# A change to a kernel

A Trainium2 kernel in raw Bass for eight cores. Each change is traced through the code before it is run; then its result is given, and at the end why.

## The inputs

From the reference program:

~~~python
kernel_name = 'mk_recurrent_d1_jaxref_2048_2f44d8'
def setup_inputs(seed: int = 0):
    np.random.seed(seed)
    _w = jnp.asarray
    def _L0_attn_setup():
        import jax, jax.numpy as jnp
        import numpy as np
        B, L, D, H = (2, 2048, 2048, 16)
        DH = D // H
        EPS = 1e-05
        def _delta_rule(q, k, v, beta):
            def step(S, inp):
                qt, kt, vt, bt = inp
                v_pred = jnp.einsum('bhk,bhkv->bhv', kt, S)
                delta = (vt - v_pred) * bt[..., None]
                S = S + kt[..., None] * delta[:, :, None, :]
                ot = jnp.einsum('bhk,bhkv->bhv', qt, S)
                return (S, ot)
            xs = (q.transpose(2, 0, 1, 3), k.transpose(2, 0, 1, 3), v.transpose(2, 0, 1, 3), beta.transpose(2, 0, 1))
            S0 = jnp.zeros(q.shape[:2] + (q.shape[-1], v.shape[-1]), q.dtype)
            _, o = jax.lax.scan(step, S0, xs)
            return o.transpose(1, 2, 0, 3)
        key = jax.random.key(seed)
        ks = jax.random.split(key, 6)
        s = 0.02
        return {'hidden_states': jax.random.normal(ks[0], (B, L, D), jnp.float32), 'Wq': jax.random.normal(ks[1], (D, D), jnp.float32) * s, 'Wk': jax.random.normal(ks[2], (D, D), jnp.float32) * s, 'Wv': jax.random.normal(ks[3], (D, D), jnp.float32) * s, 'Wb': jax.random.normal(ks[4], (D, H), jnp.float32) * s, 'o_norm_weight': jnp.ones((DH,), jnp.float32), 'Wo': jax.random.normal(ks[5], (D, D), jnp.float32) * s}
    _L0_attn_in = _L0_attn_setup()
    def _L0_ffn_setup():
        import jax, jax.numpy as jnp
        import numpy as np
        H = 2048
        E = 16
        K = 4
        I = 1408
        IS = 1408 * 2
        B, S = (1, 1024)
        key = jax.random.key(seed)
        ks = jax.random.split(key, 9)
        scale = 0.02
        return {'hidden_states': jax.random.normal(ks[0], (B, S, H), dtype=jnp.float32), 'gate_w': jax.random.normal(ks[1], (E, H), dtype=jnp.float32) * scale, 'w_gate': jax.random.normal(ks[2], (E, H, I), dtype=jnp.float32) * scale, 'w_up': jax.random.normal(ks[3], (E, H, I), dtype=jnp.float32) * scale, 'w_down': jax.random.normal(ks[4], (E, I, H), dtype=jnp.float32) * scale, 'sw_gate': jax.random.normal(ks[5], (H, IS), dtype=jnp.float32) * scale, 'sw_up': jax.random.normal(ks[6], (H, IS), dtype=jnp.float32) * scale, 'sw_down': jax.random.normal(ks[7], (IS, H), dtype=jnp.float32) * scale}
    _L0_ffn_in = _L0_ffn_setup()
    _d = {
        "L0_attn_hidden_states": _L0_attn_in["hidden_states"],
        "L0_attn_Wq": _L0_attn_in["Wq"],
        "L0_attn_Wk": _L0_attn_in["Wk"],
        "L0_attn_Wv": _L0_attn_in["Wv"],
        "L0_attn_Wb": _L0_attn_in["Wb"],
        "L0_attn_o_norm_weight": _L0_attn_in["o_norm_weight"],
        "L0_attn_Wo": _L0_attn_in["Wo"],
        "L0_ffn_gate_w": _L0_ffn_in["gate_w"],
        "L0_ffn_w_gate": _L0_ffn_in["w_gate"],
        "L0_ffn_w_up": _L0_ffn_in["w_up"],
        "L0_ffn_w_down": _L0_ffn_in["w_down"],
        "L0_ffn_sw_gate": _L0_ffn_in["sw_gate"],
        "L0_ffn_sw_up": _L0_ffn_in["sw_up"],
        "L0_ffn_sw_down": _L0_ffn_in["sw_down"],
    }
    _x0 = _d["L0_attn_hidden_states"]
    _d["L0_attn_hidden_states"] = jax.random.normal(jax.random.fold_in(jax.random.key(seed), 1), (4, 2048, 2048), dtype=_x0.dtype)
    del _x0
    return _d
~~~

## The kernel

This version passes the check below. Parts that the changes do not touch are left out, as marked.

~~~python
import numpy as np
import ml_dtypes
import concourse.bass as bass
import concourse.bacc as bacc
import concourse.mybir as mybir
from concourse.bass_utils import run_bass_kernel_spmd
from contextlib import ExitStack
F32 = mybir.dt.float32
BF16 = mybir.dt.bfloat16
U8 = mybir.dt.uint8
I32 = mybir.dt.int32
U32 = mybir.dt.uint32
# ... lines 13 to 15 left out
D = 2048
KC = 16
# ... lines 18 to 20 left out
NCH = 8
HG = 8
NE = 16
FI = 1408
NI = 11
FS = 2816
KB = 1024
NSH = 22
NT = 16
NIT = 2 * NT
# ... lines 31 to 33 left out
def build():
    nc = bacc.Bacc("TRN2", target_bir_lowering=False)
    dr = lambda name, shape, dt=F32, kind="ExternalInput": nc.dram_tensor(name, shape, dt, kind=kind).ap()
    x_own = dr("x_own", [TOK, D])
    x_pre = dr("x_pre", [TOK, D])
    wq = dr("wq", [H, 128, KC, 128])
    wkv_d = dr("wkv", [2, 4, 128, KC, 512])
    wbg_d = dr("wbg", [128, KC, 32])
    gam_d = dr("gam", [DH, 1])
    wo_d = dr("wo", [4, 128, H, 512])
    w_gate = dr("w_gate", [NE, NI, 128, KC, 128])
    w_up = dr("w_up", [NE, NI, 128, KC, 128])
    w_down = dr("w_down", [NE, HB, 128, NI, 512])
    sw_gate = dr("sw_gate", [NSH, 128, KC, 128])
    sw_up = dr("sw_up", [NSH, 128, KC, 128])
    sw_down = dr("sw_down", [HB, 2, 128, NI, 512])
    cst = dr("cst", [128, 5 * 128], BF16)
    fconst = dr("fconst", [128, 24], F32)
# ... lines 52 to 58 stand in the diff
    out_d = dr("out", [TOK, D], F32, kind="ExternalOutput")
    ctx = ExitStack()
    EN = ctx.enter_context
# ... lines 62 to 68 stand in the diff
        def cv(off_kb, dt, shape):
            n = int(np.prod(shape)) * (2 if dt == BF16 else 4)
            off = int(off_kb * KB)
            ap = ar[:, off:off + n].bitcast(dt)
            if len(shape) == 2:
                return ap.rearrange("p (a b) -> p a b", a=shape[0])
            if len(shape) == 3:
                return ap.rearrange("p (a b c) -> p a b c", a=shape[0], b=shape[1])
            if len(shape) == 4:
                return ap.rearrange("p (a b c d) -> p a b c d", a=shape[0], b=shape[1], c=shape[2])
            return ap
        wkv = [cv(16 * i, BF16, (KC, 512)) for i in range(5)]
# ... lines 81 to 89 left out
        MTG = [cv(156 + 4 * i, BF16, (HG, 2, 128)) for i in range(2)]
# ... lines 91 to 94 left out
        S = cv(172, F32, (HG, 128))
        Sbf = [cv(176 + 2 * i, BF16, (HG, 128)) for i in range(2)]
        oraw = cv(180, BF16, (HG, 128))
        ob = cv(182, BF16, (HG, 128))
        oTs = [cv(184 + 2 * i, BF16, (HG * 128,)) for i in range(2)]
# ... lines 100 to 106 stand in the diff
        xbuf = [cv(104 + 8 * i, F32, (D,)) for i in range(3)]
        xnrow = [cv(128 + 4 * i, BF16, (D,)) for i in range(2)]
        junk = cv(136, BF16, (D,))
        xnst = [cv(140 + 4 * i, BF16, (KC, 128)) for i in range(2)]
        fill = cv(148, I32, (512,))
        ebeta = cv(150, F32, (NT, NE))
        bscr = [cv(151 + i, F32, (NT * NE,)) for i in range(3)]
# ... lines 114 to 127 left out
        selc = cv(34.75, BF16, (NCH, NE))
        cum = cv(35, BF16, (NCH + 1, NE))
        oneh = cv(36, F32, (32, NE))
        prod = cv(38, F32, (32, NE))
        cntf = cv(40, F32, (NE,))
        tabs = cv(199, I32, (NE, NCH, 4))
        cnts = cv(201, I32, (NE, 12))
        tabrow = cv(201.75, I32, (32, 4))
        rowidx = cv(202.25, I32, (32,))
        a_sb = cv(0, BF16, (NI, TOK))
# ... lines 138 to 152 stand in the diff
        kss, kx, ky, kt_s, krs = (col(n, HG) for n in ("kss", "kx", "ky", "kt_s", "krs"))
        oss, ox, oy, ot_s, ors = (col(n, HG) for n in ("oss", "ox", "oy", "ot_s", "ors"))
        qe = [col("qe0", HG), col("qe1", HG)]
        PS = EN(nc.psum_tensor("PS", [128, 4096], F32)).ap()
        bank = [PS[:, b * 512:(b + 1) * 512] for b in range(8)]
# ... lines 158 to 167 left out
        consts_in = sem("consts_in")
        x_in = [sem("x_in%d" % i) for i in range(3)]
        ln_stat, ln_sq, ln_var, ln_y0, ln_xn, ln_tr, ln_evd, ln_eva = (sem(n) for n in (
            "ln_stat", "ln_sq", "ln_var", "ln_y0", "ln_xn", "ln_tr", "ln_evd", "ln_eva"))
        bg_mm, bg_ev, be_exp, be_dve, be_out = (sem(n) for n in ("bg_mm", "bg_ev", "be_exp", "be_dve", "be_out"))
        xt_st = [sem("xt_st0"), sem("xt_st1")]
        xn_st = [sem("xn_st0"), sem("xn_st1")]
        w_in = [sem("w_in%d" % i) for i in range(5)]
        wq_in = [sem("wq_in%d" % i) for i in range(3)]
        xt_in = [sem("xt_in%d" % i) for i in range(3)]
        qx_in = sem("qx_in")
        x_mm = [sem("x_mm0"), sem("x_mm1")]
        x_ev = [sem("x_ev0"), sem("x_ev1")]
        a_mm, sq_mm, mt_mm, g_mm, ks_mm, tr_mm, ku_mm = (sem(n) for n in ("a_mm", "sq_mm", "mt_mm", "g_mm", "ks_mm", "tr_mm", "ku_mm"))
        mask_ev, g1_ev, mev, mtev, gev, r_ev, u_ev, s_ev, sbf_ev = (sem(n) for n in (
            "mask_ev", "g1_ev", "mev", "mtev", "gev", "r_ev", "u_ev", "s_ev", "sbf_ev"))
        k_sq, k_x, k_sh, k_y0, k_nw, k_rs, kb_ev, v_sc = (sem(n) for n in (
            "k_sq", "k_x", "k_sh", "k_y0", "k_nw", "k_rs", "kb_ev", "v_sc"))
# ... lines 186 to 192 stand in the diff
        rt_dve, rt_d4, rt_exp, rt_cum, rt_pos, rt_rows, rt_cnt = (sem(n) for n in (
            "rt_dve", "rt_d4", "rt_exp", "rt_cum", "rt_pos", "rt_rows", "rt_cnt"))
        fill_set, fill_st, tab_sc, tab_in = sem("fill_set"), sem("fill_st"), sem("tab_sc"), sem("tab_in")
        g_in = [sem("g_in%d" % i) for i in range(5)]
        u_in = [sem("u_in%d" % i) for i in range(5)]
        dn_in = [sem("dn_in%d" % i) for i in range(3)]
        xnT_in = sem("xnT_in")
        xg_in = [sem("xg_in%d" % i) for i in range(NCH)]
        xt_mm, xt_act, xt_dve = sem("xt_mm"), sem("xt_act"), sem("xt_dve")
        gu_mm, silu_out, a_out, dn_mm, y_act, y_dve = (sem(n) for n in (
# ... lines 203 to 214 stand in the diff
        NOWN = lambda it: NCH * (it // NT) + it % NT - NCH
        NQ = lambda kind, it: NT * (it // NT) + 2 * (it % NT) + (1 if kind == "qb" else 0)
        def own(it):
            return 0 <= it < NIT and it % NT >= NCH
        def pre(it):
            return 0 <= it < NIT and it % NT < NCH
        def bank_uses():
            uses = []
            for it in range(-1, NIT + 1):
                n, c = it + 1, it - 1
                if n < NIT:
                    uses.append(("kl", n))
                if own(c):
                    uses.append(("ol", c))
                if n < NIT:
                    uses.append(("kh", n))
                if pre(it):
                    uses.append(("qa", it))
                if own(it):
                    uses.append(("pl", it))
                if own(c):
                    uses.append(("oh", c))
                if n < NIT:
                    uses.append(("vl", n))
                if pre(it):
                    uses.append(("qb", it))
                if own(it):
                    uses += [("ph", it), ("nq", it)]
                if n < NIT:
                    uses.append(("vh", n))
                if own(c):
                    uses.append(("ot", c))
                if n < NIT:
                    uses.append(("kt", n))
# ... lines 249 to 251 left out
        xbank = lambda kind, it: bank[use[kind, it] % 2]
# ... lines 253 to 256 left out
        def bank_read(e, kind, it):
            u = use[kind, it]
            e.wait_ge(x_ev[u % 2], u // 2 + 1)
# ... lines 260 to 371 left out
        def pe_nq(t, it):
            bank_free(t, "nq", it)
            t.wait_ge(qsq_ev, NOWN(it) + 1)
# ... lines 375 to 377 left out
        def pe_o(t, kind, c):
# ... lines 379 to 383 left out
            for h in range(4):
                dst = xbank(kind, c)[:, h * 128:(h + 1) * 128]
# ... lines 386 to 388 left out
        def pe_ot(t, c):
            bank_free(t, "ot", c)
            t.wait_ge(ob_ev, NOWN(c) + 1)
            for h in range(HG):
                ins = t.transpose(xbank("ot", c).bitcast(BF16)[:, h * 128:(h + 1) * 128], ob[:, h, :], ident)
            ins.then_inc(x_mm[use["ot", c] % 2], 1)
        def pe_iteration(t, it):
# ... lines 396 to 409 left out
            if own(c):
# ... lines 411 to 417 left out
            if pre(it):
                pe_q(t, "qa", it, 0)
            if own(it):
# ... lines 421 to 423 left out
            if own(c):
                pe_o(t, "oh", c)
            if pre(it):
                pe_q(t, "qa", it, 1)
# ... lines 428 to 433 left out
            if pre(it):
                pe_q(t, "qb", it, 0)
            if own(it):
# ... lines 437 to 439 left out
            if pre(it):
                pe_q(t, "qb", it, 1)
            if own(it):
                pe_nq(t, it)
            if nxt:
                pe_proj(t, "vh", n, 0)
# ... lines 446 to 449 left out
            if nxt:
                pe_proj(t, "vh", n, 1)
            if cur:
                pe_step(t, it, 6)
            if own(c):
# ... lines 455 to 457 left out
        def pe_wo(t):
            for b in range(2):
                t.wait_ge(x_ev[b], (N_USE + 1 - b) // 2)
            t.wait_ge(mev, 6 * NIT)
            t.wait_ge(u_ev, NIT)
            for nb in range(4):
# ... lines 464 to 475 stand in the diff
                        pe_route(t)
        def pe_route(t):
            t.wait_ge(rt_cum, 1)
            for tt in range(NCH):
                t.matmul(bank[7][:, tt * 16:(tt + 1) * 16], maskP, selc[:, tt, :], start=True, stop=False)
                t.matmul(bank[7][:, tt * 16:(tt + 1) * 16], ones, cum[:, tt, :], start=False, stop=True)
            t.matmul(bank[7][:, 128:144], ones, cum[:, NCH, :], start=True, stop=True).then_inc(rt_pos, 1)
        def pe_xt(t, e):
            f = (e - 1) % 2
            for q in range(NCH):
# ... lines 486 to 491 left out
                elif e:
                    t.wait_ge(a_out, NI * e - (1 if q < 2 else 0))
                for c in range(KC):
                    ins = t.transpose(pairB[(2 + q + 2 * f) % 4][:, c * 128:(c + 1) * 128],
                                      xg[q][:, c * 128:(c + 1) * 128], ident)
                ins.then_inc(xt_mm, 1)
        def pe_gu(t, e, i, n0, n1):
            f = e % 2
            n = NI * e + i
            sl, st = n % 5, (i + f) % 2
            t.wait_ge(g_in[sl], 16 * (n // 5 + 1))
            t.wait_ge(u_in[sl], 16 * (n // 5 + 1))
# ... lines 504 to 508 left out
            for w, kg in ((wgsl[sl], 0), (wusl[sl], 2)):
# ... lines 510 to 519 left out
            ins.then_inc(gu_mm, 1)
        def pe_down(t, e, wj):
            f = e % 2
            t.wait_ge(a_out, NI * (e + 1))
            for hb in range(HB):
                d = HB * e + hb
                t.wait_ge(dn_in[d % 3], 16 * (d // 3 + 1))
                for j in range(NCH):
                    if hb:
                        if j % 2 == 0:
                            t.wait_ge(y_act, 16 * e + 4 * (hb - 1) + j // 2 + 1)
                        else:
                            t.wait_ge(y_dve, 16 * e + 4 * (hb - 1) + j // 2 + 1)
                    elif e + 1 < NE:
                        if j in (0, 4):
                            t.wait_ge(xt_act, 4 * (e + 1) + 3 + j // 4)
                        if j in (2, 6):
                            t.wait_ge(xt_dve, 4 * (e + 1) + 3 + j // 4)
                    for ic in range(NI):
                        ins = t.matmul(bank[(4 + j + 4 * f) % 8].shape_from_register(wj[j]),
                                       a_sb[:, ic, j * 128:(j + 1) * 128],
# ... lines 541 to 562 stand in the diff
            t.wait_ge(xnT_in, 16)
            for i in range(NSH):
                pe_gu(t, NE, i, None, None)
            t.wait_ge(a_out, NI * NE + NSH)
            for hb in range(HB):
                for half in range(2):
                    d = HB * NE + 2 * hb + half
                    t.wait_ge(dn_in[d % 3], 16 * (d // 3 + 1))
                    for tt in range(NCH):
                        if hb and half == 0:
                            t.wait_ge(f_tot, NCH * (hb - 1) + tt + 1)
                        for ic in range(NI):
                            ins = t.matmul(bank[tt], a_sh[half][:, ic, tt * 128:(tt + 1) * 128], wdsl[d % 3][:, ic, :],
                                           start=(half == 0 and ic == 0), stop=(half == 1 and ic == NI - 1))
# ... lines 577 to 580 left out
        def pe_program(t):
# ... lines 582 to 588 left out
            for it in range(-1, NIT + 1):
# ... lines 590 to 592 left out
        def dv_ln_stat(v, r):
# ... lines 594 to 597 left out
            v.tensor_reduce(mean_c[:, m:m + 1], xbuf[x], AX.X, ALU.add).then_inc(ln_stat, 1)
            v.wait_ge(ln_stat, 8 * r + 1)
            v.tensor_scalar_mul(mean_c[:, m:m + 1], mean_c[:, m:m + 1], 1.0 / D).then_inc(ln_stat, 1)
            v.wait_ge(ln_stat, 8 * r + 2)
            v.scalar_tensor_tensor(var_c[:, m:m + 1], mean_c[:, m:m + 1], -1.0, mean_c[:, m:m + 1],
                                   ALU.mult, ALU.mult).then_inc(ln_stat, 1)
            v.wait_ge(ln_stat, 8 * r + 3)
            v.wait_ge(ln_sq, r + 1)
            v.scalar_tensor_tensor(var_c[:, m:m + 1], ssum_c[:, m:m + 1], 1.0 / D, var_c[:, m:m + 1],
                                   ALU.mult, ALU.add).then_inc(ln_stat, 1)
            v.wait_ge(ln_stat, 8 * r + 4)
            v.tensor_scalar(var_c[:, m:m + 1], var_c[:, m:m + 1], 1e-5, None, ALU.add).then_inc(ln_var, 1)
            v.wait_ge(ln_y0, r + 1)
            v.wait_ge(ln_var, r + 1)
            v.scalar_tensor_tensor(tmp_c[:, m:m + 1], var_c[:, m:m + 1], -0.5, rstd_c[:, m:m + 1],
                                   ALU.mult, ALU.mult).then_inc(ln_stat, 1)
            v.wait_ge(ln_stat, 8 * r + 5)
            v.tensor_tensor(tmp_c[:, m:m + 1], tmp_c[:, m:m + 1], rstd_c[:, m:m + 1], ALU.mult).then_inc(ln_stat, 1)
            v.wait_ge(ln_stat, 8 * r + 6)
            v.scalar_tensor_tensor(rstd_c[:, m:m + 1], tmp_c[:, m:m + 1], 1.5, rstd_c[:, m:m + 1],
                                   ALU.add, ALU.mult).then_inc(ln_stat, 1)
            v.wait_ge(ln_stat, 8 * r + 7)
            v.scalar_tensor_tensor(nmb_c[:, m:m + 1], mean_c[:, m:m + 1], -1.0, rstd_c[:, m:m + 1],
                                   ALU.mult, ALU.mult).then_inc(ln_stat, 1)
# ... lines 622 to 627 left out
        def dv_bg(v, r):
            v.wait_ge(bg_mm, r + 1)
            v.tensor_copy(blg[:, r, :], bank[4 + r % 2][:, 0:32]).then_inc(bg_ev, 1)
        def dv_beta(v):
            xx, yy, tt = bscr[0], bscr[1], bscr[2]
            v.wait_ge(be_exp, 1)
            v.tensor_scalar(xx, ebeta, 1.0, 1e30, ALU.add, ALU.min).then_inc(be_dve, 1)
# ... lines 635 to 637 left out
            v.tensor_scalar(yy.bitcast(I32), yy.bitcast(I32), -1, MAGIC, ALU.mult, ALU.add).then_inc(be_dve, 1)
            for k in range(3):
                v.wait_ge(be_dve, 3 * k + 3)
                v.scalar_tensor_tensor(tt, xx, -0.5, yy, ALU.mult, ALU.mult).then_inc(be_dve, 1)
                v.wait_ge(be_dve, 3 * k + 4)
                v.tensor_tensor(tt, tt, yy, ALU.mult).then_inc(be_dve, 1)
# ... lines 644 to 646 left out
        def dv_masks(v, it):
            v.wait_ge(a_mm, it + 1)
            v.tensor_tensor(Mb[0], Mps, bc(maskLn), ALU.mult).then_inc(mask_ev, 1)
            v.tensor_tensor(MTG[0][:, :, 0, :], Mps, bc(maskUn), ALU.mult).then_inc(mask_ev, 1)
            v.wait_ge(mask_ev, 2 * it + 2)
            v.tensor_tensor(MTG[1][:, :, 1, :], MTG[0][:, :, 0, :], bc(ident), ALU.add).then_inc(g1_ev, 1)
        def dv_state(v, c):
# ... lines 654 to 656 left out
            else:
                v.tensor_tensor(S, S, Gps, ALU.add).then_inc(s_ev, 1)
        def dv_g(v, it, j):
# ... lines 660 to 664 left out
            dst = Gf if j == 6 else MTG[(j + 1) % 2][:, :, 1, :]
            v.tensor_tensor(dst, Gps, MTG[j % 2][:, :, 1, :], ALU.add).then_inc(gev, 1)
        def dv_k_y0(v, n):
# ... lines 668 to 670 left out
            v.tensor_scalar(kx, kss, 1e-24, None, ALU.add).then_inc(k_x, 1)
# ... lines 672 to 674 left out
            v.tensor_scalar(ky.bitcast(I32), ky.bitcast(I32), -1, MAGIC, ALU.mult, ALU.add).then_inc(k_y0, 1)
        def dv_o_y0(v, c):
            no = NOWN(c)
            v.wait_ge(o_sq, 2 * no + 2)
            bank_read(v, "nq", c)
            if no:
                v.wait_ge(o_rs, no)
            v.scalar_tensor_tensor(ox, oss, 1.0 / DH, qe[c % 2], ALU.mult, ALU.add).then_inc(o_x, 1)
            v.wait_ge(o_x, no + 1)
            v.tensor_scalar(oy.bitcast(I32), ox.bitcast(I32), 1, None, ALU.logical_shift_right).then_inc(o_sh, 1)
            v.wait_ge(o_sh, no + 1)
            v.tensor_scalar(oy.bitcast(I32), oy.bitcast(I32), -1, MAGIC, ALU.mult, ALU.add).then_inc(o_y0, 1)
        def dv_kb(v, n):
# ... lines 688 to 690 left out
            v.tensor_tensor(kb[n % 3], kraw, krs.unsqueeze(2).broadcast_to([128, HG, 128]), ALU.mult).then_inc(kb_ev, 1)
        def dv_v(v, kind, n):
            h0 = 0 if kind == "vl" else 4
            g = n // NT
            bank_read(v, kind, n)
            v.tensor_tensor(vb[n % 2][:, h0:h0 + 4, :], vb[n % 2][:, h0:h0 + 4, :],
                            sqb[:, n % NT, g * HG + h0:g * HG + h0 + 4].unsqueeze(2).broadcast_to([128, 4, 128]),
                            ALU.mult).then_inc(v_sc, 1)
        def dv_p(v, kind, it):
            h0 = 0 if kind == "pl" else 4
            bank_full(v, kind, it)
            v.tensor_tensor(P[:, h0:h0 + 4, :], xbank(kind, it).rearrange("p (a b) -> p a b", a=4),
                            maskP.unsqueeze(1).broadcast_to([128, 4, 128]), ALU.mult
                            ).then_inc(x_ev[use[kind, it] % 2], 1)
        def dv_iteration(v, it):
            n, c = it + 1, it - 1
            nxt, cur, prev = n < NIT, 0 <= it < NIT, c >= 0
# ... lines 708 to 713 left out
            if own(it):
# ... lines 715 to 721 left out
            if own(it):
                dv_p(v, "ph", it)
            if own(c):
# ... lines 725 to 727 left out
            if own(it):
                bank_full(v, "nq", it)
                v.tensor_scalar(qe[it % 2], xbank("nq", it)[:, 0:HG], 1e-24, 1e-5 * DH, ALU.add, ALU.mult
# ... lines 731 to 740 left out
                v.tensor_tensor(R, vb[it % 2], Tps, ALU.subtract).then_inc(r_ev, 1)
            if own(c):
                v.wait_ge(o_rs, NOWN(c) + 1)
                v.tensor_tensor(ob, oraw, ors.unsqueeze(2).broadcast_to([128, HG, 128]), ALU.mult).then_inc(ob_ev, 1)
            if cur:
# ... lines 746 to 754 stand in the diff
                v.tensor_copy(kT[n % 2].rearrange("p a b -> p (a b)"), xbank("kt", n).bitcast(BF16)
                              ).then_inc(x_ev[use["kt", n] % 2], 1)
                dv_v(v, "vh", n)
        def dv_route(v):
            for tt in range(NCH):
                v.max(top8[:, tt, :], blg[:, NCH + tt, 16:32]).then_inc(rt_dve, 1)
                v.wait_ge(rt_dve, 2 * tt + 1)
                v.max_index(idx8[:, tt, :], top8[:, tt, :], blg[:, NCH + tt, 16:32]).then_inc(rt_dve, 1)
# ... lines 763 to 766 left out
            v.tensor_tensor(oneh, idxf.rearrange("p a b -> p (a b)").unsqueeze(2).broadcast_to([128, 32, NE]),
                            fc[:, 8:24].unsqueeze(1).broadcast_to([128, 32, NE]), ALU.is_equal).then_inc(rt_dve, 1)
            v.memset(cum[:, 0, :], 0.0).then_inc(rt_dve, 1)
            v.wait_ge(rt_dve, 19)
            with nc.allow_low_precision("whole numbers below 9 are exact"):
                v.tensor_reduce(selc, oneh.rearrange("p (t j) e -> p t e j", j=4), AX.X, ALU.add).then_inc(rt_dve, 1)
            for tt in range(NCH):
                v.wait_ge(rt_dve, 20 + tt)
                ins = v.tensor_tensor(cum[:, tt + 1, :], cum[:, tt, :], selc[:, tt, :], ALU.add)
                if tt < NCH - 1:
# ... lines 777 to 780 left out
            v.tensor_reduce(esum, e4, AX.X, ALU.add).then_inc(rt_dve, 1)
# ... lines 782 to 784 left out
            v.tensor_tensor(tabrow[:, :, 2].bitcast(F32).rearrange("p (a b) -> p a b", b=4), e4,
                            esum.unsqueeze(2).broadcast_to([128, NCH, 4]), ALU.mult).then_inc(rt_dve, 1)
            v.wait_ge(rt_pos, 1)
            v.tensor_tensor(prod.rearrange("p (t j) e -> p t j e", j=4), oneh.rearrange("p (t j) e -> p t j e", j=4),
                            bank[7][:, 0:128].rearrange("p (t e) -> p t e", e=NE).unsqueeze(2).broadcast_to([128, NCH, 4, NE]),
                            ALU.mult).then_inc(rt_dve, 1)
            v.tensor_copy(cntf, bank[7][:, 128:144]).then_inc(rt_dve, 1)
            v.wait_ge(rt_dve, 32)
            v.tensor_reduce(pos4, prod, AX.X, ALU.add).then_inc(rt_dve, 1)
            v.wait_ge(rt_dve, 33)
            v.tensor_scalar(posi, pos4, -1.0, None, ALU.add).then_inc(rt_dve, 1)
# ... lines 796 to 800 left out
            v.tensor_tensor(lo7, lo7, hi7, ALU.add).then_inc(rt_dve, 1)
            v.wait_ge(rt_dve, 38)
            v.tensor_tensor(rowidx, lo7, e8i.rearrange("p a b -> p (a b)"), ALU.add).then_inc(rt_rows, 1)
            v.tensor_scalar(cnts[0:1, :, 0], cntf[0:1, :], 1.0, 512.0, ALU.max, ALU.min).then_inc(rt_dve, 1)
            v.tensor_scalar(pos4[0:1, 0:16], cntf[0:1, :], -512.0, 1.0, ALU.add, ALU.max).then_inc(rt_dve, 1)
            v.wait_ge(rt_dve, 40)
            v.tensor_scalar(cnts[0:1, :, 1], pos4[0:1, 0:16], 512.0, None, ALU.min).then_inc(rt_dve, 1)
            for j in range(NCH):
                v.tensor_scalar(prod[0:1, j, :], cntf[0:1, :], 128.0 * j, 511.0, ALU.is_gt, ALU.mult).then_inc(rt_dve, 1)
            v.wait_ge(rt_dve, 49)
            v.tensor_scalar(cnts[0:1, :, 2:10], prod[0:1, 0:8, :].rearrange("p j e -> p e j"), 1.0, None,
                            ALU.add).then_inc(rt_cnt, 1)
        def dv_moe(v):
            for e in range(NE + 1):
                sh = e == NE
# ... lines 816 to 818 left out
                for i in range(NSH if sh else NI):
                    n = NI * e + i
                    f = e % 2
                    dst = a_sh[i // NI]
                    v.wait_ge(silu_out, n + 1)
                    v.tensor_tensor(dst[:, i % NI, :].rearrange("p (k n) -> p k n", k=2),
                                    tmp_sb[n % 2].rearrange("p (k n) -> p k n", k=2),
                                    quad[(i + f) % 2][:, 2:4, :], ALU.mult).then_inc(a_out, 1)
                if sh:
                    continue
                if e + 1 < NE:
                    for q in range(NCH):
                        dv_tr(v, e + 1, q)
                for hb in range(HB):
                    d = HB * e + hb
                    if d >= 2:
                        v.wait_ge(y_sc[d % 2], 128 * (d // 2))
                    for j in range(1, NCH, 2):
                        v.wait_ge(dn_mm, NCH * d + j + 1)
                        v.tensor_scalar(ysb[d % 2][:, j, :], bank[(4 + j + 4 * f) % 8], tabs[:, e, j, 2:3].bitcast(F32), None,
                                        ALU.mult).then_inc(y_dve, 1)
# ... lines 840 to 845 left out
                          pairB[(2 + q + 2 * f) % 4].rearrange("p (c t) -> p c t", c=KC)).then_inc(xt_dve, 1)
        def dv_final(v):
            for hb in range(HB):
                for tt in range(NCH):
                    k = NCH * hb + tt
# ... lines 851 to 857 stand in the diff
                    v.wait_ge(f_mul, k + 1)
                    v.tensor_tensor(y[:, 0, :], y[:, 3, :], xf[k % 3], ALU.add).then_inc(f_sum, 1)
        def dv_program(v):
            v.wait_ge(consts_in, CONSTS)
            dv_ln_stat(v, 0)
# ... lines 863 to 870 left out
            for it in range(-1, NIT + 1):
# ... lines 872 to 902 left out
        def ac_k(a, kind, n):
# ... lines 904 to 907 left out
            a.copy(kraw[:, h0:h0 + 4, :], xbank(kind, n).rearrange("p (a b) -> p a b", a=4)).then_inc(x_ev[use[kind, n] % 2], 1)
            if n:
                a.wait_ge(k_x, n)
            bank_read(a, kind, n)
# ... lines 912 to 914 left out
        def ac_o(a, kind, c):
            h0 = 0 if kind == "ol" else 4
            bank_full(a, kind, c)
            if NOWN(c):
                a.wait_ge(ob_ev, NOWN(c))
                a.wait_ge(o_x, NOWN(c))
            a.copy(oraw[:, h0:h0 + 4, :], xbank(kind, c).rearrange("p (a b) -> p a b", a=4)).then_inc(x_ev[use[kind, c] % 2], 1)
# ... lines 922 to 925 left out
        def ac_q(a, kind, it):
            idx = NQ(kind, it) % 16
            bank_full(a, kind, it)
            a.copy(q_sb[:, idx % 8, (idx // 8) * 512:(idx // 8 + 1) * 512], xbank(kind, it)).then_inc(x_ev[use[kind, it] % 2], 1)
# ... lines 930 to 973 left out
        def ac_wo(a):
            for k in range(32):
                a.wait_ge(wo_mm, k + 1)
                if k >= 4:
                    a.wait_ge(s_st[k % 4], 16 * (k // 4))
                a.copy(sst[k % 4], bank[k % 6]).then_inc(wo_ev, 1)
# ... lines 980 to 988 left out
        def ac_moe(a):
            ac_tr(a, 0)
            for e in range(NE + 1):
                sh = e == NE
                f = e % 2
                for i in range(NSH if sh else NI):
                    n = NI * e + i
                    a.wait_ge(gu_mm, n + 1)
# ... lines 997 to 1004 left out
                for hb in range(HB):
                    d = HB * e + hb
                    if d >= 2:
                        a.wait_ge(y_sc[d % 2], 128 * (d // 2))
                    for j in range(0, NCH, 2):
                        a.wait_ge(dn_mm, NCH * d + j + 1)
                        a.activation(ysb[d % 2][:, j, :], bank[(4 + j + 4 * f) % 8], AF.Copy,
                                     scale=tabs[:, e, j, 2:3].bitcast(F32)).then_inc(y_act, 1)
            for k in range(HB * NCH):
                y = yl[k % 3]
                a.wait_ge(f_tot, k + 1)
                a.activation(y[:, 2, :], y[:, 1, :], AF.Silu).then_inc(f_silu, 1)
        def ac_program(a):
# ... lines 1018 to 1026 left out
            for sl in range(2):
                a.wait_ge(xt_st[sl], 16 * NCH)
                a.wait_ge(xn_st[sl], 16 * NCH // 2)
            for it in range(-1, NIT + 1):
# ... lines 1031 to 1050 left out
        def sp_xt(s, n):
            if n >= 3:
                bank_read(s, "vh", n - 3)
            s.dma_start(out=xt[n % 3].rearrange("p c t -> p (c t)"), in_=xt_d[n % NT]).then_inc(xt_in[n % 3], 16)
        def sp_qx(s, b):
            if b:
                bank_read(s, "qb", NT * ((b - 1) // 2) + 4 * ((b - 1) % 2) + 3)
            r0 = NCH + 4 * (b % 2)
            s.dma_start(out=qx.rearrange("p a c t -> p a (c t)"), in_=xt_d[r0:r0 + 4].rearrange("a p n -> p a n")).then_inc(qx_in, 16)
# ... lines 1060 to 1070 stand in the diff
            for n in range(3):
                sp_xt(s, n)
            s.wait_ge(be_out, 1)
# ... lines 1074 to 1090 stand in the diff
                s.wait_ge(wo_ev, k + 1)
                s.dma_start(out=s_d[tt * 128:(tt + 1) * 128, nb * 512:(nb + 1) * 512], in_=sst[k % 4]).then_inc(s_st[k % 4], 16)
        def sp_program(s):
            sp_ln(s)
            sp_attention(s)
            sp_s(s)
            s.wait_ge(xt_mm, NCH * NE)
# ... lines 1098 to 1112 stand in the diff
                    sp_out(s, k - 2)
            sp_out(s, HB * NCH - 2)
# ... lines 1115 to 1120 stand in the diff
            s.dma_start(out=out_d[tt * 128:(tt + 1) * 128, hb * 512:(hb + 1) * 512], in_=yl[sl][:, 0, :]).then_inc(out_st[sl], 16)
        def gp_w(g, piece):
            if piece >= 5:
                kinds = ("kl", "kh", "vl", "vh")
                bank_read(g, kinds[(piece - 5) % 4], NT * ((piece - 5) // 4) + NT - 1)
            for half in range(2):
                g.dma_start(out=wkv[piece % 5][:, 8 * half:8 * half + 8, :], in_=wkv_d[piece // 4, piece % 4][:, 8 * half:8 * half + 8, :]
                            ).then_inc(w_in[piece % 5], 16)
        def gp_wq(g, idx):
            if idx >= 3:
                it = NT * ((idx - 3) // 16) + ((idx - 3) % 16) // 2
                bank_read(g, "qa" if (idx - 3) % 2 == 0 else "qb", it)
            g.dma_start(out=wqs[idx % 3], in_=wq[HG * (idx // 16) + idx % 8]).then_inc(wq_in[idx % 3], 16)
        def gp_newton(g, x, y, t, y0_ready, steps, base):
            g.wait_ge(*y0_ready)
            for k in range(3):
                if k:
                    g.wait_ge(steps, base + 4 * k)
                g.tensor_tensor(t, x, y, ALU.mult).then_inc(steps, 1)
                g.wait_ge(steps, base + 4 * k + 1)
                g.tensor_tensor(t, t, y, ALU.mult).then_inc(steps, 1)
                g.wait_ge(steps, base + 4 * k + 2)
                g.tensor_scalar(t, t, -0.5, 1.5, ALU.mult, ALU.add).then_inc(steps, 1)
                g.wait_ge(steps, base + 4 * k + 3)
                g.tensor_tensor(y, y, t, ALU.mult).then_inc(steps, 1)
            g.wait_ge(steps, base + 12)
        def gp_k_rs(g, n):
# ... lines 1148 to 1151 left out
            g.tensor_tensor(krs, ky, sqb[:, n % NT, gg * HG:(gg + 1) * HG], ALU.mult).then_inc(k_rs, 1)
        def gp_o_rs(g, c):
            no = NOWN(c)
            gp_newton(g, ox, oy, ot_s, (o_y0, no + 1), o_nw, 12 * no)
            if no:
                g.wait_ge(ob_ev, no)
            g.tensor_copy(ors, oy).then_inc(o_rs, 1)
        def gp_attention(g):
            for it in range(-1, NIT + 1):
                n, c = it + 1, it - 1
                if own(it):
                    bank_read(g, "qb", NT * (it // NT) + 7)
                    if NOWN(it):
                        bank_read(g, "nq", NT * ((NOWN(it) - 1) // NCH) + NCH + (NOWN(it) - 1) % NCH)
                    tsl = slice((it % NCH) * 128, (it % NCH + 1) * 128)
                    g.tensor_tensor(qsq, q_sb[:, :, tsl], q_sb[:, :, tsl], ALU.mult).then_inc(qsq_ev, 1)
# ... lines 1168 to 1170 left out
                if n < NIT:
                    gp_k_rs(g, n)
                if own(c):
# ... lines 1174 to 1188 left out
            for nb in range(1, 4):
                gp_wo(g, nb)
        def gp_wo(g, nb):
            if nb == 0:
                bank_read(g, "vh", NT - 1)
            else:
                bank_read(g, ("kl", "kh", "vl")[nb - 1], NIT - 1)
            for half in range(2):
                g.dma_start(out=wkv[WO_SLOT[nb]][:, 8 * half:8 * half + 8, :], in_=wo_d[nb][:, 8 * half:8 * half + 8, :]
                            ).then_inc(wo_in[nb], 16)
# ... lines 1199 to 1204 left out
        def gp_gu(g, e, i):
            n = NI * e + i
            if n >= 5:
                g.wait_ge(gu_mm, n - 4)
            wg2, wu2 = (w_gate[e, i], w_up[e, i]) if e < NE else (sw_gate[i], sw_up[i])
            g.dma_start(out=wgsl[n % 5], in_=wg2).then_inc(g_in[n % 5], 16)
            g.dma_start(out=wusl[n % 5], in_=wu2).then_inc(u_in[n % 5], 16)
        def gp_wd(g, e, hb):
            d = HB * e + hb
            if d >= 3:
                g.wait_ge(dn_mm, NCH * (d - 2))
            g.dma_start(out=wdsl[d % 3], in_=w_down[e, hb]).then_inc(dn_in[d % 3], 16)
        def gp_wdsh(g, m):
            d = HB * NE + m
            if m < 3:
                g.wait_ge(dn_mm, NCH * (d - 2))
            elif m % 2:
                g.wait_ge(sh_half, (m - 3) // 2 + 1)
# ... lines 1223 to 1230 stand in the diff
                                     in_offset=bass.IndirectOffsetOnAxis(ap=tabs[:, e, q, 0:1], axis=0),
                                     bounds_check=TOK - 1, oob_is_err=False).then_inc(xg_in[q], 16)
        def gp_scatter(g, e, hb):
            d = HB * e + hb
            for j in range(NCH):
# ... lines 1236 to 1239 left out
                g.indirect_dma_start(out=yb_d[hb], out_offset=bass.IndirectOffsetOnAxis(ap=tabs[:, e, j, 1:2], axis=0),
                                     in_=ysb[d % 2][:, j, :], in_offset=None,
                                     bounds_check=4 * TOK - 1, oob_is_err=False).then_inc(y_sc[d % 2], 16)
        def gp_program(g):
            g.dma_start(out=csb, in_=cst).then_inc(consts_in, 16)
            g.dma_start(out=gam_sb, in_=gam_d).then_inc(consts_in, 16)
# ... lines 1246 to 1257 left out
            bank_read(g, "ot", NIT - 1)
            for i in range(5):
                gp_gu(g, 0, i)
            gp_tab(g)
            g.wait_ge(tab_sc, 16 * 32)
            g.dma_start(out=tabs, in_=tab_d.rearrange("(p r) c -> p (r c)", p=128)).then_inc(tab_in, 16)
# ... lines 1264 to 1280 stand in the diff
                    gp_gu(g, e + 1, i)
                for hb in range(HB):
                    gp_scatter(g, e, hb)
                    d = HB * e + hb + 3
                    if d < HB * NE:
# ... lines 1286 to 1306 stand in the diff
                pe_program(t)
            @blk.vector
            def _(v):
                dv_program(v)
            @blk.scalar
# ... lines 1312 to 1330 left out
def kernel(**inputs):
# ... lines 1332 to 1343 left out
    wkv = np.empty((2, 4, 128, KC, 512), dtype=np.float32)
    for g in range(2):
        for p in range(4):
            w = wk if p < 2 else wv
            n0 = 1024 * g + 512 * (p % 2)
            wkv[g, p] = w[:, n0:n0 + 512].reshape(KC, 128, 512).transpose(1, 0, 2)
    wq = np.ascontiguousarray(wq.reshape(KC, 128, H, 128).transpose(2, 1, 0, 3))
    wo = np.ascontiguousarray(wo.reshape(H, 128, 4, 512).transpose(2, 1, 0, 3))
    wbg = np.ascontiguousarray(np.concatenate([wb.reshape(KC, 128, H), gate_w.T.reshape(KC, 128, NE)], axis=2).transpose(1, 0, 2))
# ... lines 1353 to 1360 left out
    up_rows = lambda w, nb: np.ascontiguousarray(w.reshape(-1, KC, 128, nb, 128).transpose(0, 3, 2, 1, 4))
    dn_rows = lambda w, nb: np.ascontiguousarray(w.reshape(-1, nb, NI, 128, HB, 512).transpose(0, 4, 1, 3, 2, 5))
# ... lines 1363 to 1384 left out
~~~

## The check

Each version is built for the chip and then run in the instruction-level simulator with its race detector on. The run must end, and the outputs must be finite and agree with the reference within bounds. A version can fail by a data race, a semaphore race, a deadlock, NaN or inf, wrong values, a read of memory that it has not written, or a refusal by the build. The simulator fills memory that was never written with NaN and refuses most reads of bytes that still belong to an earlier tile.

## Change 1, to the kernel above

~~~diff
--- before.py
+++ after.py
@@ -52,7 +52,7 @@
     ticonst = dr("ticonst", [128, 32, 4], I32)
     xn_d = dr("xn_d", [TOK, D], BF16, "Internal")
     xt_d = dr("xt_d", [NT, 128, D], BF16, "Internal")
-    ot_d = dr("ot_d", [2, NCH, 128, HG * 128], BF16, "Internal")
+    ot_d = dr("ot_d", [NCH, 128, HG * 128], BF16, "Internal")
     s_d = dr("s_d", [TOK, D], BF16, "Internal")
     tab_d = dr("tab_d", [128 * 128, 4], I32, "Internal")
     yb_d = [dr("yb_d%d" % hb, [4 * TOK, 512], F32, "Internal") for hb in range(HB)]
@@ -62,7 +62,7 @@
     with ctx:
         sb = lambda name, shape, dt: EN(nc.sbuf_tensor(name, shape, dt)).ap()
         sem = lambda name: EN(nc.semaphore(name))
-        ar = sb("ar", [128, 203 * KB], U8)
+        ar = sb("ar", [128, 205 * KB], U8)
         csb = sb("csb", [128, 5 * 128], BF16)
         gam_sb = sb("gam_sb", [DH, 1], F32)
         fc = sb("fc", [128, 24], F32)
@@ -100,7 +100,8 @@
         qsq = cv(188, BF16, (HG, 128))
         sqb = cv(191, F32, (NT, NE))
         blg = cv(192, F32, (NT, 32))
-        ow = cv(80, BF16, (NCH, 2, HG, 128))
+        ow0 = [cv(104 + 2 * i, BF16, (HG, 128)) for i in range(NCH)]
+        ow1 = [cv(o, BF16, (HG, 128)) for o in (80, 82, 84, 86, 88, 90, 184, 186)]
         sst = [cv(195 + i, BF16, (512,)) for i in range(4)]
         WO_SLOT = (3, 4, 0, 1)
         PIECE = {"kl": 0, "kh": 1, "vl": 2, "vh": 3}
@@ -138,15 +139,17 @@
         ysb = [cv(22 + 16 * i, F32, (NCH, 512)) for i in range(2)]
         tmp_sb = [cv(54 + 2 * i, BF16, (TOK,)) for i in range(2)]
         xgT = cv(58, BF16, (KC, TOK))
-        xg = [cv(112 + 4 * i, BF16, (D,)) for i in range(NCH)]
+        xg = [cv(o, BF16, (D,)) for o in (120, 124, 128, 132, 136, 140, 112, 116)]
         wgsl = [cv(144 + 4 * i, BF16, (KC, 128)) for i in range(5)]
         wusl = [cv(164 + 4 * i, BF16, (KC, 128)) for i in range(5)]
         wdsl = [cv(o, BF16, (NI, 512)) for o in (184, 90, 101)]
         xnT = cv(112, BF16, (NCH, KC, 128))
         a_sh = [a_sb, cv(58, BF16, (NI, TOK))]
         yl = [cv(112 + 8 * i, F32, (4, 512)) for i in range(3)]
+        ye = [cv(o, F32, (4, 512)) for o in (90, 98, 184)]
+        ysum = [cv(o, F32, (512,)) for o in [22 + 2 * i for i in range(16)] + [80 + 2 * i for i in range(5)] + [195, 197, 203]]
         xf = [cv(136 + 2 * i, F32, (512,)) for i in range(3)]
-        sf = [cv(195 + i, BF16, (512,)) for i in range(3)]
+        sf = [cv(144 + i, BF16, (512,)) for i in range(3)]
         col = lambda name, n: sb(name, [128, n], F32)
         mean_c, ssum_c, var_c, tmp_c, rstd_c, nmb_c = (col(n, 2) for n in (
             "mean_c", "ssum_c", "var_c", "tmp_c", "rstd_c", "nmb_c"))
@@ -186,7 +189,7 @@
         o_sq, o_x, o_sh, o_y0, o_nw, o_rs, ob_ev, qsq_ev = (sem(n) for n in (
             "o_sq", "o_x", "o_sh", "o_y0", "o_nw", "o_rs", "ob_ev", "qsq_ev"))
         ot_st = [sem("ot_st0"), sem("ot_st1")]
-        ow_in = [sem("ow_in%d" % i) for i in range(NCH)]
+        ow_in = sem("ow_in")
         wo_in = [sem("wo_in%d" % i) for i in range(4)]
         wo_mm, wo_ev = sem("wo_mm"), sem("wo_ev")
         s_st = [sem("s_st%d" % i) for i in range(4)]
@@ -203,12 +206,14 @@
             "gu_mm", "silu_out", "a_out", "dn_mm", "y_act", "y_dve"))
         y_sc = [sem("y_sc0"), sem("y_sc1")]
         sh_half, sh_mm = sem("sh_half"), sem("sh_mm")
+        ye_in = [sem("ye_in%d" % i) for i in range(3)]
         yl_in = [sem("yl_in%d" % i) for i in range(3)]
         xs_in = [sem("xs_in%d" % i) for i in range(3)]
         f_pair, f_ysum, f_tot, f_silu, f_mul, f_sum = (sem(n) for n in (
             "f_pair", "f_ysum", "f_tot", "f_silu", "f_mul", "f_sum"))
         out_st = [sem("out_st%d" % i) for i in range(3)]
         CONSTS = 80
+        NSUM = len(ysum)
         Y_ALL = 128 * 2 * NE
         NKU = lambda it: it - it // NT
         NKS = lambda it: it - it // NT - 1
@@ -464,12 +469,12 @@
                 t.wait_ge(wo_in[nb], 32)
                 for tt in range(NCH):
                     k = nb * NCH + tt
-                    if nb == 0:
-                        t.wait_ge(ow_in[tt], 32)
+                    if k == 0:
+                        t.wait_ge(ow_in, 16 * NCH)
                     if k >= 6:
                         t.wait_ge(wo_ev, k - 5)
                     for h in range(H):
-                        ins = t.matmul(bank[k % 6], ow[:, tt, h // HG, h % HG, :], wkv[WO_SLOT[nb]][:, h, :],
+                        ins = t.matmul(bank[k % 6], (ow0 if h < HG else ow1)[tt][:, h % HG, :], wkv[WO_SLOT[nb]][:, h, :],
                                        start=(h == 0), stop=(h == H - 1))
                     ins.then_inc(wo_mm, 1)
                     if k == 7:
@@ -541,22 +546,25 @@
                                        wdsl[d % 3][:, ic, :].shape_from_register(wj[j]),
                                        start=(ic == 0), stop=(ic == NI - 1))
                     ins.then_inc(dn_mm, 1)
+        def pe_width(t, e, k):
+            sr = t.shape_register(10 * (e % 2) + k)
+            n = t.value_load(cnts[0:1, e, k:k + 1], min_val=1, max_val=512)
+            t.move_shape([sr], [[(1, n)]])
+            return sr
         def pe_moe(t):
             t.wait_ge(wo_ev, 32)
             t.wait_ge(rt_cnt, 1)
             t.wait_ge(rt_rows, 1)
+            following = [pe_width(t, 0, k) for k in range(10)]
             pe_xt(t, 0)
             for e in range(NE):
-                widths = []
-                for k in range(10):
-                    sr = t.shape_register(10 * (e % 2) + k)
-                    n = t.value_load(cnts[0:1, e, k:k + 1], min_val=1, max_val=512)
-                    t.move_shape([sr], [[(1, n)]])
-                    widths.append(sr)
+                widths, following = following, []
                 t.wait_ge(xt_act, 4 * (e + 1))
                 t.wait_ge(xt_dve, 4 * (e + 1))
                 for i in range(NI):
                     pe_gu(t, e, i, widths[0], widths[1])
+                    if i < 10 and e + 1 < NE:
+                        following.append(pe_width(t, e + 1, i))
                 if e + 1 < NE:
                     pe_xt(t, e + 1)
                 pe_down(t, e, widths[2:])
@@ -746,9 +754,19 @@
                 dv_g(v, it, 6)
             if own(c):
                 bank_full(v, "ot", c)
-                if NOWN(c) >= 2:
-                    v.wait_ge(ot_st[NOWN(c) % 2], 16 * (NOWN(c) // 2))
-                v.tensor_scalar(oTs[NOWN(c) % 2], xbank("ot", c).bitcast(BF16), gam_sb[:, 0:1], None, ALU.mult
+                no = NOWN(c)
+                if no < NCH:
+                    dst = oTs[no % 2]
+                    if no >= 2:
+                        v.wait_ge(ot_st[no % 2], 16 * (no // 2))
+                else:
+                    dst = ow1[no - NCH].rearrange("p h t -> p (h t)")
+                    if no == NCH:
+                        bank_read(v, "qa", NT + 7)
+                        bank_read(v, "qb", NT + 7)
+                        for sl in range(2):
+                            v.wait_ge(ot_st[sl], 16 * NCH // 2)
+                v.tensor_scalar(dst, xbank("ot", c).bitcast(BF16), gam_sb[:, 0:1], None, ALU.mult
                                 ).then_inc(x_ev[use["ot", c] % 2], 1)
             if nxt:
                 bank_full(v, "kt", n)
@@ -851,7 +869,9 @@
                     y = yl[k % 3]
                     v.wait_ge(sh_mm, k + 1)
                     v.wait_ge(f_ysum, k + 1)
-                    v.tensor_tensor(y[:, 1, :], y[:, 0, :], bank[tt], ALU.add).then_inc(f_tot, 1)
+                    if 3 <= k < NSUM:
+                        v.wait_ge(out_st[k % 3], 16 * (k // 3))
+                    v.tensor_tensor(y[:, 1, :], ysum[k] if k < NSUM else y[:, 0, :], bank[tt], ALU.add).then_inc(f_tot, 1)
                     v.wait_ge(f_silu, k + 1)
                     v.wait_ge(xs_in[k % 3], 32 * (k // 3 + 1))
                     v.tensor_tensor(y[:, 3, :], y[:, 2, :], sf[k % 3], ALU.mult).then_inc(f_mul, 1)
@@ -1060,11 +1080,14 @@
         def sp_ot(s, c):
             no = NOWN(c)
             bank_read(s, "ot", c)
-            s.dma_start(out=ot_d[c // NT, c % NT - NCH], in_=oTs[no % 2]).then_inc(ot_st[no % 2], 16)
-        def sp_ow(s, tt):
-            for g in range(2):
-                s.wait_ge(ot_st[tt % 2], 16 * ((NCH * g + tt) // 2 + 1))
-                s.dma_start(out=ow[:, tt, g, :, :].rearrange("p h t -> p (h t)"), in_=ot_d[g, tt]).then_inc(ow_in[tt], 16)
+            s.dma_start(out=ot_d[no], in_=oTs[no % 2]).then_inc(ot_st[no % 2], 16)
+        def sp_ow(s):
+            bank_read(s, "qa", NT + 7)
+            bank_read(s, "qb", NT + 7)
+            for sl in range(2):
+                s.wait_ge(ot_st[sl], 16 * NCH // 2)
+            for tt in range(NCH):
+                s.dma_start(out=ow0[tt].rearrange("p h t -> p (h t)"), in_=ot_d[tt]).then_inc(ow_in, 16)
         def sp_attention(s):
             for r in range(2):
                 s.wait_ge(xt_st[r], 16 * 8)
@@ -1074,17 +1097,16 @@
             sp_qx(s, 0)
             for it in range(NIT + 1):
                 n, c = it + 1, it - 1
-                if own(c):
+                if own(c) and c < NT:
                     sp_ot(s, c)
+                if it == NT + 8:
+                    sp_ow(s)
                 if n + 2 < NIT and it >= 0:
                     sp_xt(s, n + 2)
                 if it % NT == 3 and it < NIT:
                     sp_qx(s, 2 * (it // NT) + 1)
                 if it == 7:
                     sp_qx(s, 2)
-            bank_read(s, "vh", NIT - 1)
-            for tt in range(NCH):
-                sp_ow(s, tt)
         def sp_s(s):
             for k in range(32):
                 nb, tt = k // NCH, k % NCH
@@ -1098,15 +1120,20 @@
             s.dma_start(out=xnT.rearrange("p a c t -> p a (c t)"), in_=xt_d[NCH:NT].rearrange("a p n -> p a n")).then_inc(xnT_in, 16)
             for sl in range(4):
                 s.wait_ge(s_st[sl], 16 * 8)
-            s.wait_ge(gu_mm, NI * NE + NSH)
             s.wait_ge(y_sc[0], Y_ALL)
             s.wait_ge(y_sc[1], Y_ALL)
+            for k in range(NSUM):
+                if k >= 3:
+                    s.wait_ge(f_ysum, k - 2)
+                sp_y(s, k, ye[k % 3], ye_in[k % 3])
+            s.wait_ge(gu_mm, NI * NE + NSH)
             for k in range(HB * NCH):
                 hb, tt, sl = k // NCH, k % NCH, k % 3
                 rows, cols = slice(tt * 128, (tt + 1) * 128), slice(hb * 512, (hb + 1) * 512)
                 if k >= 3:
                     s.wait_ge(out_st[sl], 16 * (k // 3))
-                s.dma_start(out=yl[sl], in_=yb_d[hb].rearrange("(t j) n -> t j n", j=4)[rows]).then_inc(yl_in[sl], 16)
+                if k >= NSUM:
+                    sp_y(s, k, yl[sl], yl_in[sl])
                 s.dma_start(out=xf[sl], in_=x_own[rows, cols]).then_inc(xs_in[sl], 16)
                 s.dma_start(out=sf[sl], in_=s_d[rows, cols]).then_inc(xs_in[sl], 16)
                 if k >= 2:
@@ -1115,6 +1142,9 @@
             sp_out(s, HB * NCH - 1)
             for sl in range(3):
                 s.wait_ge(out_st[sl], 16 * ((HB * NCH - 1 - sl) // 3 + 1))
+        def sp_y(s, k, dst, landed):
+            rows = slice(k % NCH * 128, (k % NCH + 1) * 128)
+            s.dma_start(out=dst, in_=yb_d[k // NCH].rearrange("(t j) n -> t j n", j=4)[rows]).then_inc(landed, 16)
         def sp_out(s, k):
             hb, tt, sl = k // NCH, k % NCH, k % 3
             s.wait_ge(f_sum, k + 1)
@@ -1223,8 +1253,8 @@
             else:
                 g.wait_ge(sh_mm, NCH * ((m - 3) // 2 + 1))
             g.dma_start(out=wdsl[d % 3], in_=sw_down[m // 2, m % 2]).then_inc(dn_in[d % 3], 16)
-        def gp_gather(g, e):
-            for q in range(NCH):
+        def gp_gather(g, e, tiles):
+            for q in tiles:
                 if e:
                     g.wait_ge(xt_mm, NCH * (e - 1) + q + 1)
                 g.indirect_dma_start(out=xg[q], out_offset=None, in_=xn_d,
@@ -1264,17 +1294,17 @@
             g.wait_ge(tab_in, 16)
             for sl in range(2):
                 g.wait_ge(xn_st[sl], 16 * NCH // 2)
-                g.wait_ge(ot_st[sl], 16 * NCH)
-            gp_gather(g, 0)
+            gp_gather(g, 0, range(6))
+            g.wait_ge(wo_mm, 32)
+            gp_gather(g, 0, (6, 7))
             gp_wd(g, 0, 0)
-            g.wait_ge(wo_mm, 32)
             gp_wd(g, 0, 1)
             gp_wd(g, 0, 2)
             for e in range(NE):
                 for i in range(5, 8):
                     gp_gu(g, e, i)
                 if e + 1 < NE:
-                    gp_gather(g, e + 1)
+                    gp_gather(g, e + 1, range(NCH))
                 for i in range(8, NI):
                     gp_gu(g, e, i)
                 for i in range(5):
@@ -1286,21 +1316,23 @@
                         gp_wd(g, d // HB, d % HB)
             for i in range(5, NSH):
                 gp_gu(g, NE, i)
+                for k in range(2 * (i - 5), min(2 * (i - 4), NSUM)):
+                    gp_sum(g, k, ye[k % 3], (ye_in[k % 3], 16 * (k // 3 + 1)), ysum[k])
             for m in range(3):
                 gp_wdsh(g, m)
             for hb in range(HB):
                 if hb + 1 < HB:
                     gp_wdsh(g, 2 * hb + 3)
-                for tt in range(NCH):
-                    k = NCH * hb + tt
-                    y = yl[k % 3]
-                    g.wait_ge(yl_in[k % 3], 16 * (k // 3 + 1))
-                    g.tensor_tensor(y[:, 0, :], y[:, 0, :], y[:, 1, :], ALU.add).then_inc(f_pair, 1)
-                    g.tensor_tensor(y[:, 2, :], y[:, 2, :], y[:, 3, :], ALU.add).then_inc(f_pair, 1)
-                    g.wait_ge(f_pair, 2 * k + 2)
-                    g.tensor_tensor(y[:, 0, :], y[:, 0, :], y[:, 2, :], ALU.add).then_inc(f_ysum, 1)
+                for k in range(max(NCH * hb, NSUM), NCH * (hb + 1)):
+                    gp_sum(g, k, yl[k % 3], (yl_in[k % 3], 16 * (k // 3 - (NSUM - 1 - k % 3) // 3)), yl[k % 3][:, 0, :])
                 if hb + 1 < HB and 2 * hb + 4 < 2 * HB:
                     gp_wdsh(g, 2 * hb + 4)
+        def gp_sum(g, k, y, landed, dst):
+            g.wait_ge(*landed)
+            g.tensor_tensor(y[:, 0, :], y[:, 0, :], y[:, 1, :], ALU.add).then_inc(f_pair, 1)
+            g.tensor_tensor(y[:, 2, :], y[:, 2, :], y[:, 3, :], ALU.add).then_inc(f_pair, 1)
+            g.wait_ge(f_pair, 2 * k + 2)
+            g.tensor_tensor(dst, y[:, 0, :], y[:, 2, :], ALU.add).then_inc(f_ysum, 1)
         with nc.Block() as blk:
             @blk.tensor
             def _(t):
~~~

### Trace

1. Hunks in order.
- `ot_d` loses its group axis: 8 tiles.
- `ar` grows from 203 to 205 KiB.
- `ow` (80..112) becomes `ow0` (104..120) and `ow1` (80..92, 184..188).
- `xg` order becomes 120..144, then 112 and 116.
- `ye` (90, 98, 184) and 24 `ysum` tiles are new; `sf` moves to 144.
- `ow_in` becomes one semaphore; `ye_in` x3 is new.
- `pe_wo` takes new operands and one wait.
- `pe_width` loads are interleaved with gate/up.
- DVE writes group 1 straight into `ow1`.
- `dv_final` reads `ysum` for k < 24.
- `sp_ot`/`sp_ow` move; the final `vh` wait goes.
- SP loads `ye` before the `gu_mm` wait.
- `gp_gather` is split; the Pool `ot_st` wait goes; the sums move into the shared gate/up loop.

2. Space. `ar` is 205*1024 = 209920 B; `csb` 1280, `gam_sb` 4, `fc` 96; six columns of 8 B = 48; ten of 32 B = 320; `qe` 64. The printed total is 211732. With 32-byte rounding it is 211904. About 208 KiB, or about 212,800, is usable after the descriptor scratch, so the printed tensors fit by about 900 B. Any further SBUF tensor would stand on an unprinted line.

3. Is `ow1` free when DVE starts on it? Group 1 begins at `no` = 8: c = 24, iteration 25. DVE waits `bank_read(v, "qa", NT + 7)` and the same for "qb", the last query projections (it = 23). Their evacuations imply that PE has finished reading the last `wqs` and `qx`. The layout lines for 80..104 are left out, so that 80..92 is `wqs` cannot be confirmed; its 12 KiB and the chosen waits are consistent with that. Slots 184 and 186 are `oTs`, written at `no` = 14 and 15; DVE has waited `ot_st[sl]` >= 64, four stores per slot, all of group 0. Closed there.

4. `sp_ow` at it == 24: stores of c = 8..15 were issued at it = 9..16, and `ot_st` >= 64 covers both the DRAM reads and the slots. Could SP block PE? At it = 23 SP already issued `sp_xt(26)`; PE at iteration 23 needs only n = 24. The query evacuation arrives and SP proceeds. The last `sp_qx` is b = 3 at it = 19, so no later load touches that buffer. `qx` takes 16 KiB, matching 104..120, though its line is unprinted.

5. Does `pe_wo` see both halves? `ow0`: eight loads add 128 and `t.wait_ge(ow_in, 16 * NCH)` demands all of them, with no partial value waited. `ow1`: each DVE write increments `x_ev` for "ot", and `pe_wo` first waits for the full count on both banks. Head h selects group h // 8 and index h % 8; `ot_d[no]` with `no` = 0..7 gives token tile tt. Values match.

6. Early gathers. Tiles 0..5 write 120..144, bytes that the old gather also wrote at this point. Tiles 6 and 7 lie over `ow0` at 112..120 and follow `g.wait_ge(wo_mm, 32)`. The removed `ot_st` wait guarded 184..188 from `gp_wd(g, 0, 0)`; that load now also follows `wo_mm` 32, after PE's reads of `ow1`. `wdsl[1]` and `wdsl[2]` follow too. PE reaches `wo_mm` 32 before needing tiles 6 and 7, so no cycle forms.

7. `pe_width`: e = 0 uses shape registers 0..9 and loads 10..19 during its gate/up. During e = 1, 0..9 are rewritten; `pe_down` of e = 0 is earlier in the PE stream. Eleven steps with `i < 10` give ten entries. `rt_cnt` is waited before the first load.

8. `ysum` bytes. 22..54 is `ysb`: `y_sc` at full count means every scatter has read it. 80..90 is the tail of `xgT` (58..90); the last expert's scatters imply its matmuls are done, and `a_sh[1]` ends at 80. 195..199 is `sst`: SP waits all four `s_st` before the first `sp_y`. 203..205 is new. `tabs` starts at 199. Pool writes only after `ye_in`, so these orders carry over.

9. `ye` bytes lie in the three `wdsl` slots. Expert down matmuls are finished by `y_sc`, so the loads are safe. Reload k waits `f_ysum` k-2: k = 3 waits 1, k = 23 waits 21. `ye_in` counts k // 3 + 1 match.

10. Do shared down weights overwrite `ye` too early? d = 64, 65, 66 go to slots 1, 2, 0: 90..101, 101..112, 184..195. `gp_sum` 22 and 23 run at i = 16; i = 17..21 issue only gate/up loads waiting `gu_mm`. Then `gp_wdsh` waits `dn_mm` 496, 504, 512, long met. Nothing waits for `f_ysum` 24. The last add of k = 23 reads 184..186 and 188..190; m = 2 rewrites them. That add and the load share Pool's stream, with ten SWDGE loads and two `gp_wdsh` loads between. The Trainium skill's GPSIMD page warns that consecutive Pool instructions are not a barrier between Q7 cores: each starts the next when its own share is done. So a core's read could in principle trail the load. Only Pool's program order separates them; the earlier adds of k = 23 are covered by `f_pair` 48. This place stays open: a read issued first, then a distant write, ordered by one queue and no semaphore.

11. Final loop. `yl_in`: k = 24 gives 8 - 23 // 3 = 1, so 16; k = 25 and 26 also 16; k = 27 gives 32. SP loads `yl` only from 24 and first waits `out_st`. For 3 <= k < 24 DVE waits `out_st[k % 3]` before touching `y`. `sp_out(k - 3)` is issued in SP trip k-1, so the wait is met.

12. `sf` at 144..147 lies in `wgsl[0]`; SP loads it after `gu_mm` reaches 198, the last reader. `yl[:, 1]` over `xnT` is written after `sh_mm`, later than all gate/up matmuls.

13. Hang check at the tail: hb = 0..2 run no sums; PE at hb = 3 needs `f_tot` 17..24, which needs sums 0..23, done early. `gp_wdsh(7)` waits `sh_half` 3, which does not need sums 24..31. No cycle.

14. Weighing: nothing printed gives wrong values, a hang or an unwritten read. The riskiest new access is the `wdsl[0]` load over `ye[2]` in step 10, held only by Pool's in-order stream; if the detector demands a semaphore there, the failure would be a data race. The unseen layout at 80..120 is the second risk. The forecast leans to a pass, with B as the alternative.

Verdict before the run: it passes the check (chance of passing: 59 in 100).

### Result

The version failed with a data race.

~~~text
RaceCondition: Single-core race (core 0)
WRITE(ar) without proper synchronization with prior op READ(ar) which is Pool instruction #1933, but this WRITE is only synchronized with Pool instructions through #1932. The current op is SDMA packets on SWDGE queue 0 (qPoolDynamic) engines 0,1,2,3,4,5,6,7,8,9,10,11,12,13,14,15 (#1197 on engine 0).
Prior Instruction I-48710 :  PL TensorTensor wait:S[f_pair]>=48 out=[dt.float32@ar_set+51968:[[52480, 128], [1, 512]]] in=[dt.float32@ar_set+47104:[[52480, 128], [1, 512]], dt.float32@ar_set+48128:[[52480, 128], [1, 512]]] op=AluOpType.add  update:S[f_ysum]++1
Current Instruction I-48731 :  PL DMACopy wait:S[dn_mm]>=512 out=[dt.bfloat16@ar_set+94208:[[104960, 128], [1, 5632]]] in=[dt.float32@sw_down_set+1441792:[[5632, 128], [1, 5632]]] queue=qPoolDynamic mode=Copy oob_is_err=True cce_op=AluOpType.bypass single_packet=False ant_dge_precooked=False  update:S[dn_in0]+=16
~~~

## Why change 1 failed

Another version passed the same check. Against the failing version:

~~~diff
--- before.py
+++ after.py
@@ -1318,6 +1318,7 @@
                 gp_gu(g, NE, i)
                 for k in range(2 * (i - 5), min(2 * (i - 4), NSUM)):
                     gp_sum(g, k, ye[k % 3], (ye_in[k % 3], 16 * (k // 3 + 1)), ysum[k])
+            g.wait_ge(f_ysum, NSUM)
             for m in range(3):
                 gp_wdsh(g, m)
             for hb in range(HB):
~~~

The message names one pair. The read is the last add of `gp_sum` for k = 23. It waits `S[f_pair]>=48`, reads `ar` at float32 offsets 47104 and 48128 (184 and 188 KiB, rows 0 and 2 of `ye[2]`) and writes offset 51968 (203 KiB, `ysum[23]`). The write is `gp_wdsh(g, 2)`: d = 66, slot 0, bf16 offset 94208, again 184 KiB, 11264 bytes, so it covers both operands. Its wait, `dn_mm` >= 512, counts expert down-projection matmuls and says nothing about the sums.

The wait `f_pair` >= 2*23 + 2 = 48 orders everything through the two pair adds of k = 23 (#1932). The last add (#1933) increments only `f_ysum`, and nothing before the load waits for count 24. The message supplies the deciding rule: issue order on Pool does not order a DMA's write after an earlier Pool instruction's read.

`g.wait_ge(f_ysum, NSUM)` waits for 24, before the first `gp_wdsh`. That is a real cure: the load cannot be issued until the add has completed.

On a chip it is open: the GPSIMD page says consecutive Pool instructions are no barrier between cores, but it does not speak of a Pool-issued DMA's write after a Pool read. Twelve weight loads stand between, so whether the bytes would be hit is unclear; not run.

The trace in hindsight. Step 10 found the exact pair: "Nothing waits for `f_ysum` 24", and m = 2 rewrites 184..186 and 188..190. Taken literally the quoted words are too wide, since `dv_final` waits for that count at k = 23, but only after `sh_mm` 24 and so after this load; nothing ahead of the load waits for it. Its bytes, its `dn_mm` counts and the twelve intervening loads recount correctly. It then left the place open as "ordered by one queue and no semaphore", and step 14 treated Pool's in-order stream as probably enough.

That leaned on order of issue, against the GPSIMD warning that step 10 itself cited. The printed code shows how the kernel treats a like case, a Pool instruction that reads what an earlier one wrote: `gp_sum` puts `g.wait_ge(f_pair, 2 * k + 2)` between Pool adds of the same stream, and `gp_newton` waits after every step. A distance of twelve loads is not a completion signal. The edge is missing on every schedule, so the forecast should have been a failure by a data race.

Step 9, "the loads are safe", covered only the loads into `ye`; the reverse direction was the fault.

To carry over. When buffers are newly placed over DMA slots, check that each refill follows a wait or an explicit drain that covers the last reader. A Pool compute read followed by a Pool-issued DMA write to the same bytes needs such a wait or drain, however many instructions lie between.
